# Prologue staging of the split, transposed activations: wider buffering, store tracking and the place of the first adjacency checks

A Trainium2 kernel in raw Bass, reviewed for correctness before it was run.

## The reference

~~~python
import numpy as np
import jax
import jax.numpy as jnp
def _softmax(x, axis=-1):
    return jax.nn.softmax(x, axis=axis)
def _gelu(x):
    return jax.nn.gelu(x, approximate=True)
def _silu(x):
    return jax.nn.silu(x)
def _sigmoid(x):
    return jax.nn.sigmoid(x)
def _layernorm(x, axis=-1, eps=1e-05):
    m = jnp.mean(x, axis=axis, keepdims=True)
    v = jnp.var(x, axis=axis, keepdims=True)
    return (x - m) / jnp.sqrt(v + eps)
def _scatter_add(tgt, idx, src, axis=0):
    return tgt.at[idx].add(src)
def _segment_sum(src, seg, n):
    return jax.ops.segment_sum(src, seg, n)
kernel_name = 'mk_adj_preln_d1_adj_r2_a1c786'
def setup_inputs(seed: int=0):
    np.random.seed(seed)
    _w = jnp.asarray
    def _rec_inputs():
        import jax
        import jax.numpy as jnp
        _gk = jax.random.key(seed)
        x = -0.0005207 + 1.001 * jax.random.normal(jax.random.fold_in(_gk, 1), (8, 1024, 64), jnp.float32)
        _a = jax.random.bernoulli(jax.random.fold_in(_gk, 2), 0.0078125, (8, 1024, 1024))
        adj = _a.astype(jnp.int32)
        return (x, adj)
    x, adj = _rec_inputs()
    def _L0_gnn_setup():
        import jax, jax.numpy as jnp
        import numpy as np
        B, M, D, H, NBT = (128, 128, 64, 8, 5)
        NEG_SLOPE = 0.2
        key = jax.random.key(seed)
        ks = jax.random.split(key, 10)
        s = 1.0 / np.sqrt(D)
        sp = 1.0 / np.sqrt(D * H)
        return {'atom_embeddings': jax.random.normal(ks[0], (B, M, D), dtype=jnp.float32), 'edges': jax.random.randint(ks[1], (B, M, M), 0, NBT, dtype=jnp.int32), 'Wq': jax.random.normal(ks[2], (D, D * H), dtype=jnp.float32) * s, 'bq': jnp.zeros((D * H,), dtype=jnp.float32), 'Wk': jax.random.normal(ks[3], (D, D * H), dtype=jnp.float32) * s, 'bk': jnp.zeros((D * H,), dtype=jnp.float32), 'Wv': jax.random.normal(ks[4], (D, D * H), dtype=jnp.float32) * s, 'bv': jnp.zeros((D * H,), dtype=jnp.float32), 'edge_bias': jax.random.normal(ks[5], (NBT, H), dtype=jnp.float32) * 0.1, 'Wp': jax.random.normal(ks[6], (D * H, D), dtype=jnp.float32) * sp, 'bp': jnp.zeros((D,), dtype=jnp.float32)}
    _L0_gnn_all = _L0_gnn_setup()
    _L0_gnn_in = {k: v for k, v in _L0_gnn_all.items() if k in ('Wq', 'bq', 'Wk', 'bk', 'Wv', 'bv', 'edge_bias', 'Wp', 'bp')}
    del _L0_gnn_all
    return {'x': x, 'adj': adj, 'L0_gnn_Wq': _L0_gnn_in['Wq'], 'L0_gnn_bq': _L0_gnn_in['bq'], 'L0_gnn_Wk': _L0_gnn_in['Wk'], 'L0_gnn_bk': _L0_gnn_in['bk'], 'L0_gnn_Wv': _L0_gnn_in['Wv'], 'L0_gnn_bv': _L0_gnn_in['bv'], 'L0_gnn_edge_bias': _L0_gnn_in['edge_bias'], 'L0_gnn_Wp': _L0_gnn_in['Wp'], 'L0_gnn_bp': _L0_gnn_in['bp']}
def reference(x, adj, L0_gnn_Wq, L0_gnn_bq, L0_gnn_Wk, L0_gnn_bk, L0_gnn_Wv, L0_gnn_bv, L0_gnn_edge_bias, L0_gnn_Wp, L0_gnn_bp):
    import jax
    import jax.numpy as jnp
    def _L0_gnn_ref(atom_embeddings, edges, Wq, bq, Wk, bk, Wv, bv, edge_bias, Wp, bp):
        import jax, jax.numpy as jnp
        import numpy as np
        B, M, D, H, NBT = (128, 128, 64, 8, 5)
        NEG_SLOPE = 0.2
        b, m, d = atom_embeddings.shape
        h = edge_bias.shape[1]
        q = (atom_embeddings @ Wq + bq).reshape(b, m, h, d)
        k = (atom_embeddings @ Wk + bk).reshape(b, m, h, d)
        v = (atom_embeddings @ Wv + bv).reshape(b, m, h, d)
        scale = 1.0 / jnp.sqrt(jnp.asarray(d, dtype=q.dtype))
        scores = jnp.einsum('bmhd,bnhd->bhmn', q, k) * scale
        scores = scores + jnp.transpose(edge_bias[edges], (0, 3, 1, 2))
        scores = jax.nn.leaky_relu(scores, NEG_SLOPE)
        mask = (edges > 0)[:, None, :, :]
        scores = jnp.where(mask, scores, jnp.asarray(-1000000000.0, dtype=scores.dtype))
        attn = jax.nn.softmax(scores, axis=-1)
        out = jnp.einsum('bhmn,bnhd->bmhd', attn, v).reshape(b, m, h * d)
        return out @ Wp + bp
    h = jnp.maximum(_layernorm(x, axis=-1), 0.0)
    x = x + _L0_gnn_ref(h, adj, L0_gnn_Wq, L0_gnn_bq, L0_gnn_Wk, L0_gnn_bk, L0_gnn_Wv, L0_gnn_bv, L0_gnn_edge_bias, L0_gnn_Wp, L0_gnn_bp)
    return x
_drawn_inputs = setup_inputs
def setup_inputs(seed=0):
    import zlib
    import numpy as np
    out = dict(_drawn_inputs(seed))
    spreads = {'L0_gnn_bq': (0.0, 0.8),
     'L0_gnn_bk': (0.0, 0.8),
     'L0_gnn_bv': (0.0, 0.1),
     'L0_gnn_bp': (0.0, 0.1)}
    factors = {'L0_gnn_edge_bias': 6.929}
    for name, (base, spread) in spreads.items():
        noise = np.random.default_rng([zlib.crc32(name.encode()), seed]).standard_normal(out[name].shape)
        drawn = base * np.exp(spread * noise) if base else spread * noise
        out[name] = jnp.asarray(drawn.astype(out[name].dtype))
    for name, factor in factors.items():
        out[name] = (out[name] * factor).astype(out[name].dtype)
    return out
~~~

## The kernel before

This version passed the check below.

Parts that the change does not touch are left out, as marked.

~~~python
from contextlib import ExitStack
import concourse.bass as bass
from concourse import mybir
ALU = mybir.AluOpType
ACT = mybir.ActivationFunctionType
AX_X = mybir.AxisListType.X
F32 = mybir.dt.float32
F32R = mybir.dt.float32r
BF16 = mybir.dt.bfloat16
I32 = mybir.dt.int32
P = 128
NEG = -(2.0 ** 100)
LEAST = -3.0e38
EPS = 1e-5
def preln_graph_attention(nc, x, adj, Wq, bq, Wk, bk, Wv, bv, edge_bias, Wp, bp, out):
    B, M, D = x.shape
    H = edge_bias.shape[1]
    assert (D, H, M % (8 * P)) == (64, 8, 0) and M == 1024
    TILES = B * M // P
    TPG = M // P
    MT = TPG // 2
    BLK = MT * P
    PAIRS = H // 2
    UNITS = 2 * H * MT
    QSCALE = 1.0 / 8.0
    A, Y, TURN, SUM, EXP = 3, 4, 5, 5, 6
    PV, DEN_INV, O_COPY, ROWS, NORM, ADD = 15, 18, 22, 24, 25, 26
    CONST = 22
    QT = 5
    TWO_IN = 2
    BETA = 54
# ... lines 32 to 36 left out
    with ExitStack() as ctx:
        def sb(name, shape, dt=F32):
            return ctx.enter_context(nc.sbuf_tensor(name, shape, dt))
        def sem(name):
            return ctx.enter_context(nc.semaphore(name))
# ... lines 42 to 77 left out
        hi_store = nc.dram_tensor("hi_store", (D, B * M), F32, kind="Internal").ap()
        lo_store = nc.dram_tensor("lo_store", (D, B * M), F32, kind="Internal").ap()
# ... lines 80 to 92 left out
        square_sum = temp[:, 3648:3712]
        row_sum = temp[:, 3392:3456]
        row_var = temp[:, 3456:3520]
        row_std = temp[:, 3520:3584]
        row_rstd = temp[:, 3584:3648]
        bank = [ctx.enter_context(nc.psum_tensor(f"bank{i}", [P, 1024 if i < 2 else 512], F32)) for i in range(6)]
        score_banks = bank[0:2]
        turn_banks = bank[2:4]
        o_bank = bank[4]
# ... lines 102 to 105 left out
        ident_ready = sem("ident_ready")
        ones_ready = sem("ones_ready")
        sums_ready = sem("sums_ready")
        centered = sem("centered")
# ... lines 110 to 122 left out
        h_turned = sem("h_turned")
        h_hi = sem("h_hi")
        h_lo = sem("h_lo")
        parts_stored = [sem(f"parts_stored{i}") for i in range(4)]
        parts_in = sem("parts_in")
        adj_landed = [sem(f"adj_landed{i}") for i in range(2)]
# ... lines 129 to 155 left out
        o_copied = sem("o_copied")
        o_rows = sem("o_rows")
        o_normed = sem("o_normed")
        res_added = sem("res_added")
        x_res_in = [sem(f"x_res_in{i}") for i in range(2)]
        out_done = [sem(f"out_done{i}") for i in range(2)]
        def graph_of(b, k):
            return (b, k) if k < UNITS else (b + 1, k - UNITS)
        def runs(b, k):
            return k >= 0 and not (isinstance(b, int) and b % B == B - 1 and k >= UNITS)
        def data(b, general):
            return b - B if general else b
        def every(k, lag, period):
            return (k - lag) // period if k >= lag and (k - lag) % period == 0 else None
        def later(count, least=1):
            return not isinstance(count, int) or count >= least
        ADDS = 1 + H
        BLOCKS = [*range(2 * B - 1, 3, -1), 0, 1, 2, 3]
        def slot_before(j):
            return max(i for i in range(j) if BLOCKS[i] % 4 == BLOCKS[j] % 4)
        def added_before(b, p):
            return ADDS * (2 * b + p // PAIRS) + 1 + 2 * (p % PAIRS)
        def v_batch(b, k):
            if isinstance(b, int) and b % B == 0 and k == 1:
                return 0
            if isinstance(b, int) and b % B == 0 and k < 0:
                return None
            i = (k + 2) // 4
            if (k + 2) % 4 or i % 16 >= 8 or not runs(b, k + 2):
                return None
            return i if i < 16 else i - 8
        def beta_graph(b, k):
            if isinstance(b, int) and b % B == 0 and k == 0:
                return b
            return b + 1 if k == BETA and runs(b, UNITS) else None
        block = ctx.enter_context(nc.Block())
        @block.sync
        def _(sp):
            sp.dma_start(x_all[:, 32:64, :], x_tiles[:, 32:64, :]).then_inc(x_in[1], 16)
            def load_adj(b, n, general=False):
                if later(TPG * b + n, 2):
                    sp.wait_ge(masks_ready, TPG * b + n - 1)
                    if not general:
                        sp.wait_ge(adj_checked, TPG * b + n - 1)
                src = adj_tiles[bass.ds(TPG * data(b, general) + n, 1)].rearrange("a p n -> (a p) n")
                sp.dma_start(adj_in[:, n % 2, :], src).then_inc(adj_landed[n % 2], 16)
            def load_x(b, half, general=False):
                sp.dma_start(x_res[:, half], x_blocks[bass.ds(2 * data(b, general) + half, 1)].rearrange("a p t d -> p (a t) d"))\
                    .then_inc(x_res_in[half], 16)
            def store_out(b, half, general):
                sp.wait_ge(res_added, ADDS * (2 * b + half + 1))
                sp.dma_start(out_blocks[bass.ds(2 * data(b, general) + half, 1)].rearrange("a p t d -> p (a t) d"), x_res[:, half])\
                    .then_inc(out_done[half], 16)
                sp.wait_ge(out_done[half], 16 * b + 16)
            sp.wait_ge(x_in[0], 16)
            for n in range(2):
                load_adj(0, n)
            for j in range(2 * B):
                sp.wait_ge(h_lo, j + 1)
                k = BLOCKS[j]
                cols = slice(BLK * (k % 4), BLK * (k % 4) + BLK)
                for part, store in ((h_twice_hi, hi_store), (h_twice_lo, lo_store)):
                    sp.dma_start(store[:, BLK * k:BLK * k + BLK], part[0:D, cols].bitcast(F32))\
                        .then_inc(parts_stored[k % 4], 16)
                if j in (3, 6):
                    load_adj(0, j // 3 + 1)
            for part, rows in ((h_twice_hi, slice(0, D)), (h_twice_lo, slice(D, P))):
                sp.dma_start(h_stack[rows, :].bitcast(F32), part[rows, 0:M].bitcast(F32)).then_inc(stack_in, 16)
            for i in range(4):
                sp.wait_ge(parts_stored[i], 32 * B // 2)
            for half in range(2):
                load_x(0, half)
            for n in range(4, TPG):
                load_adj(0, n)
            def load_parts(b, general):
                rows_of = data(b, general)
                for part, store in ((h_twice_hi, hi_store), (h_twice_lo, lo_store)):
                    for rows in (slice(0, D), slice(D, P)):
                        sp.dma_start(part[rows, bass.ds(M * (b % 2), M)].bitcast(F32),
                                     store[:, bass.ds(M * rows_of, M)]).then_inc(parts_in, 16)
            def load_stack(b, general):
                rows_of = data(b, general)
                for rows, store in ((slice(0, D), hi_store), (slice(D, P), lo_store)):
                    sp.dma_start(h_stack[rows, :].bitcast(F32), store[:, bass.ds(M * rows_of, M)]).then_inc(stack_in, 16)
            def graphs(start, general):
                with sp.Fori(start, start + B - 1) as b:
                    sp.wait_ge(scores_ready, UNITS * b + 1)
                    load_parts(b + 1, general)
                    sp.wait_ge(v_products, TPG * b + TPG)
                    load_stack(b + 1, general)
                    for n in range(TPG, TPG + 4):
                        load_adj(b, n, general)
                    store_out(b, 0, general)
                    load_x(b + 1, 0, general)
                    for n in range(TPG + 4, 2 * TPG):
                        load_adj(b, n, general)
                    store_out(b, 1, general)
                    load_x(b + 1, 1, general)
                for half in range(2):
                    store_out(start + B - 1, half, general)
            graphs(0, False)
            sp.wait_ge(kinds_known, 1)
            with sp.If(sp.value_load(other_kinds[0:1, 0:1]) > 0):
                sp.wait_ge(scores_ready, UNITS * B)
                load_parts(B, True)
                sp.wait_ge(v_products, TPG * B)
                load_stack(B, True)
                for half in range(2):
                    load_x(B, half, True)
                for n in range(TPG):
                    load_adj(B, n, True)
                graphs(B, True)
        @block.gpsimd
        def _(pool):
            nc.gpsimd.memset(ident[:, :], 0.0).then_inc(ident_zero, 1)
            pool.wait_ge(ident_zero, 1)
            nc.gpsimd.affine_select(out=ident[:, :], in_=ident[:, :], compare_op=ALU.not_equal, fill=1.0, base=0,
                                    pattern=[[-1, P]], channel_multiplier=1).then_inc(ident_ready, 1)
            nc.gpsimd.memset(ones, 1.0).then_inc(ones_ready, 1)
            nc.gpsimd.memset(minus_half[:, :], -0.5).then_inc(ones_ready, 1)
            def make_mask(b, n, general):
                pool.wait_ge(adj_landed[n % 2], 16 * (MT * b + n // 2 + 1))
                g, t = n // TPG, n % TPG
                if later(b + g, 1):
                    pool.wait_ge(scores_taken, UNITS * (b + g - 1) + UNITS // 2 if t < MT else UNITS * (b + g))
                pool.nop(nofuse=True)
                first, second, *ops = (4.0, 0.0, ALU.min, ALU.max) if general else (-1.0, -NEG, ALU.add, ALU.mult)
                nc.gpsimd.tensor_scalar(masks[:, t, :], adj_in[:, n % 2, :], first, second, *ops)\
                    .then_inc(masks_ready, 1)
# ... lines 285 to 327 left out
        def _(pe):
            pe.wait_ge(weights_in, 16 * 10)
            pe.wait_ge(ident_ready, 1)
            for src, dst, c0 in ((wq_in, turn_banks[0], 0), (wk_in, turn_banks[0], 256), (wv_in, turn_banks[1], 0)):
                for c in range(PAIRS):
                    last = pe.transpose(dst[:, c0 + D * c:c0 + D * c + D], src[:, P * c:P * c + P], ident[0:D, 0:D])
            last.then_inc(w_turned, 1)
            pe.wait_ge(wT_ready, 3)
            pe.wait_ge(ones_ready, 1)
            pe.wait_ge(bias_products, PAIRS)
            for a in range(2):
                rows = slice(D * a, D * a + D)
                first, second = score_banks[a][:, 0:512], score_banks[a][:, 512:1024]
                for c in range(PAIRS):
                    pe.matmul(first[0:D, D * c:D * c + D], wqT[rows, c, :], wkT[rows, c, :], start=True, stop=True)
                    pe.matmul(first[0:D, 256 + c:257 + c], wqT[rows, c, :], bk_col[rows, c:c + 1], start=True, stop=True)
                    pe.matmul(second[0:D, D * c:D * c + D], wvT[rows, c, :], wp_in[rows, c, :], start=True, stop=True)
                    pe.matmul(second[rows, 256 + c:257 + c], wkT[rows, c, :], bq_col[rows, c:c + 1],
                              start=True, stop=True)
                sums = (o_bank, misc)[a][:, 0:PAIRS]
                pe.matmul(sums, ones[rows, :], bqk[rows, :], start=True, stop=False)
                last = pe.matmul(sums, ones[0:1, :], eb_row[:, a, :], start=False, stop=True)
            last.then_inc(fold_ready, 1)
            for c in range(PAIRS):
                pe.matmul(turn_banks[0][:, 0:D], ones, wp_bv[:, c, :], start=(c == 0), stop=False)
            pe.matmul(turn_banks[0][:, 0:D], ones[0:1, :], bp_row, start=False, stop=True).then_inc(fold_ready, 1)
            pe.wait_ge(folded, 6)
            def turn_h(j):
                k = BLOCKS[j]
                pe.wait_ge(h_twice_ready, 1 + (k < B))
                if j >= 4:
                    pe.wait_ge(h_lo, slot_before(j) + 1)
                dst = score_banks[k % 4 // 2][:, 512 * (k % 2):512 * (k % 2) + 512]
                for t in range(MT):
                    last = pe.transpose(dst[:, P * t:P * t + P],
                                        h_doubled[:, MT * k + t].rearrange("p a d -> p (a d)"), ident[:, :])
                last.then_inc(h_turned, 1)
            for j in range(2 * B):
                turn_h(j)
            def scores(b, k):
                u = UNITS * b + k
                gb, kk = graph_of(b, k)
                p, a, mt = kk // 8, kk // MT % 2, kk % MT
                if kk % MT == 0:
                    pe.wait_ge(q_lo, 4 * PAIRS * b + k // MT + 1)
                if later(u, 2):
                    pe.wait_ge(scores_taken, u - 1)
                for j in range(2):
                    dst = score_banks[k % 2][:, 512 * j:512 * j + 512]
                    stat = qt[:, p % 2, a, P * mt:P * mt + P]
                    keys = bass.ds(M * (gb % 2) + 512 * j, 512)
                    pe.matmul(dst, stat, h_twice_hi[:, keys], start=True, stop=False)
                    last = pe.matmul(dst, stat, h_twice_lo[:, keys], start=False, stop=True)
                last.then_inc(scores_ready, 1)
            def free_misc(b, k):
                for past in range(k - 1, k - 24, -1):
                    if every(past, ROWS, 8) is not None and runs(b, past - ROWS):
                        return pe.wait_ge(o_normed, 2 * PAIRS * b + every(past, ROWS, 8) + 1)
                    if isinstance(b, int) and (b, past) == (B - 1, BETA):
                        return pe.wait_ge(check_ready, 2)
                    if beta_graph(b, past) is not None:
                        return pe.wait_ge(beta_ready, 2 * beta_graph(b, past) + 2)
                    if v_batch(b, past) is not None:
                        return pe.wait_ge(v_copied, TPG * b + v_batch(b, past) + 1)
                    if (past + QT) % 8 == 0 and runs(b, past + QT):
                        return pe.wait_ge(q_lo, 2 * (2 * PAIRS * b + (past + QT) // 8) + 2)
            def project_q(b, k):
                gb, kk = graph_of(b, k)
                half, c = kk // (UNITS // 2), kk // 8 % PAIRS
                if k == UNITS:
                    pe.wait_ge(parts_in, 64 * b + 64)
                for i, part in enumerate((h_twice_hi, h_twice_lo)):
                    last = pe.matmul(misc[:, :], g_parts[:, P * c:P * c + P],
                                     part[:, bass.ds(M * (gb % 2) + BLK * half, BLK)], start=(i == 0), stop=(i == 1))
                last.then_inc(q_products, 1)
            def project_v(b, i):
                heads = slice(256 * (i % TPG // 4), 256 * (i % TPG // 4) + 256)
                if i % TPG == 0:
                    pe.wait_ge(stack_in, 32 * (b + i // TPG) + 32)
                for j in range(2):
                    dst = misc[:, 256 * j:256 * j + 256]
                    keys = slice(P * (i % 4 * 2 + j), P * (i % 4 * 2 + j) + P)
                    pe.matmul(dst, h_stack[:, keys], vp_hi[:, heads], start=True, stop=False)
                    last = pe.matmul(dst, h_stack[:, keys], vp_lo[:, heads], start=False, stop=True)
                last.then_inc(v_products, 1)
            def project_beta(g):
# ... lines 414 to 428 left out
            def weigh_v(b, p, s):
                if s == 0:
# ... lines 431 to 433 left out
                    if p % (2 * PAIRS) < PAIRS:
                        pe.wait_ge(v_copied, TPG * (b + p // (2 * PAIRS)) + 4 * (p % PAIRS // 2) + 4)
                for t in range(s if s <= TWO_IN else s + 1, s + 1 if s < TWO_IN else s + 2):
                    for a in range(2):
                        last = pe.matmul(o_bank[D * a:D * a + D, :], vproj[:, t, p % PAIRS, D * a:D * a + D],
# ... lines 439 to 441 left out
            def step(b, k):
# ... lines 443 to 468 left out
                if runs(b, k - TURN):
                    turn_y(b, k - TURN)
            pe.wait_ge(h_lo, 2 * B - 2)
            def graphs(start):
                project_q(start, 0)
# ... lines 474 to 488 left out
        def _(act):
            for dst, src in ((wq_in, Wq), (wk_in, Wk), (wv_in, Wv),
                             (wp_in, Wp.rearrange("(c p) d -> p c d", p=P))):
                act.dma_start(dst, src).then_inc(weights_in, 16)
            for dst, src in ((bq_col, bq), (bk_col, bk), (bv_col, bv)):
                with nc.allow_non_contiguous_dma(reason="three vectors of 512"):
                    act.dma_start(dst, src.rearrange("(c p) -> p c", p=P)).then_inc(weights_in, 16)
            act.dma_start(bp_row, bp.rearrange("(a d) -> a d", a=1)).then_inc(weights_in, 16)
            act.dma_start(temp[0:1, 2896:2904], edge_bias[1:2, :]).then_inc(weights_in, 16)
            act.dma_start(kind_bias[:, :, :].rearrange("p k h -> p (k h)"),
                          edge_bias.rearrange("(a k) h -> a (k h)", a=1).to_broadcast([P, 5 * H])).then_inc(weights_in, 16)
            act.dma_start(x_all[:, 0:32, :], x_tiles[:, 0:32, :]).then_inc(x_in[0], 16)
            def check_adj(b, n):
                i = TPG * b + n
                act.wait_ge(adj_landed[n % 2], 16 * (MT * b + n // 2 + 1))
                if later(i, 1):
                    act.wait_ge(adj_checked, i)
                nc.scalar.activation(exp_unused[:, :], adj_in[:, n % 2, :], ACT.Square, bias=minus_half[:, :],
                                     accum_out=adj_check[:, bass.ds(i, 1)]).then_inc(adj_checked, 1)
            for i in (1, 0):
                t = slice(32 * i, 32 * i + 32)
                act.wait_ge(centered, 2 - i)
                nc.scalar.activation(x_sq[:, t, :], x_all[:, t, :], ACT.Square).then_inc(squares_ready, 1)
                if i == 1:
                    act.wait_ge(w_turned, 1)
                    for dst, src in ((wqT, turn_banks[0][:, 0:256]), (wkT, turn_banks[0][:, 256:512]),
                                     (wvT, turn_banks[1][:, 0:256])):
                        nc.scalar.activation(dst, src.rearrange("p (c d) -> p c d", d=D), ACT.Copy)\
                            .then_inc(wT_ready, 1)
            for i in (1, 0):
                t = slice(32 * i, 32 * i + 32)
                act.wait_ge(var_ready, 2 - i)
                nc.scalar.activation(row_std[:, t], row_var[:, t], ACT.Sqrt).then_inc(std_ready, 1)
            act.wait_ge(ones_ready, 2)
            for n in range(2):
                check_adj(0, n)
            act.wait_ge(fold_ready, 1)
            g_hi = g_parts[0:D, :].rearrange("p (c a d) -> p a c d", a=2, d=D)
            for a in range(2):
                first, second = score_banks[a][:, 0:512], score_banks[a][:, 512:1024]
                nc.scalar.activation(g_hi[:, a], first[0:D, 0:256].rearrange("p (c d) -> p c d", d=D),
                                     ACT.Copy, scale=QSCALE).then_inc(hi_weights, 1)
                for rows in (slice(0, D), slice(D, P)):
                    nc.scalar.activation(u_twice[rows, 0:H].rearrange("p (c a) -> p a c", a=2)[:, a],
                                         first[0:D, 256:260], ACT.Copy, scale=QSCALE).then_inc(hi_weights, 1)
                    nc.scalar.activation(vp_hi[rows, :].rearrange("p (c a d) -> p a c d", a=2, d=D)[:, a],
                                         second[0:D, 0:256].rearrange("p (c d) -> p c d", d=D), ACT.Copy)\
                        .then_inc(hi_weights, 1)
            for n, i in enumerate((1, 0)):
                act.wait_ge(h_ready, n + 1)
                t = slice(32 * i, 32 * i + 32)
                nc.scalar.activation(h_doubled[:, t, 1, :], h_doubled[:, t, 0, :], ACT.Copy).then_inc(h_twice_ready, 1)
            for j in range(2 * B):
                k = BLOCKS[j]
                act.wait_ge(h_turned, j + 1)
                if j >= 4:
                    act.wait_ge(parts_stored[k % 4], 32 * (j // 4))
                nc.scalar.activation(h_twice_hi[:, BLK * (k % 4):BLK * (k % 4) + BLK],
                                     score_banks[k % 4 // 2][:, 512 * (k % 2):512 * (k % 2) + 512], ACT.Copy)\
                    .then_inc(h_hi, 1)
            def q_hi_parts(b, k):
                c = k // 8 % PAIRS
                act.wait_ge(q_products, 2 * PAIRS * b + k // 8 + 1)
                for a in range(2):
                    rows = slice(D * a, D * a + D)
                    nc.scalar.activation(qt[0:D, k // 8 % 2, a, :], misc[rows, :], ACT.Identity,
                                         bias=q_bias[rows, c:c + 1]).then_inc(q_hi, 1)
            def copy_v(b, i):
                c, t = i % TPG // 4 * 2, i % 4 * 2
                act.wait_ge(v_products, TPG * b + i + 1)
                if later(TPG * b + i, TPG):
                    act.wait_ge(pv_done, 2 * PAIRS * (b + i // TPG - 1) + PAIRS + c + 2)
                nc.scalar.activation(vproj[:, t:t + 2, c:c + 2, :],
                                     misc[:, :].rearrange("p (t c d) -> p t c d", t=2, c=2), ACT.Copy)\
                    .then_inc(v_copied, 1)
            def exp(b, k):
                u = UNITS * b + k
                p, a, mt = k // 8, k // MT % 2, k % MT
# ... lines 567 to 573 left out
            def sum_exp(b, k, general):
# ... lines 575 to 580 left out
                if not general:
                    checks = 4 + (k + SUM - 2) // 8
                    act.wait_ge(adj_checked, TPG * b + (checks if runs(b, UNITS) else min(checks, TPG)))
                act.wait_ge(y_ready, u + 1)
                nc.scalar.activation(exp_unused[:, :], w[:, k % 8, :], ACT.Exp, scale=0.8,
                                     accum_out=den[:, p % 2, mt, a:a + 1]).then_inc(den_sums, 1)
            def step(b, k, general):
                if runs(b, k - EXP):
                    exp(b, k - EXP)
                if (k + QT) % 8 == 0 and runs(b, k + QT):
                    q_hi_parts(b, k + QT)
                i = v_batch(b, k)
                if i is not None:
                    copy_v(b, i)
                if runs(b, k - SUM):
                    sum_exp(b, k - SUM, general)
                n = (k + 23) // 8
                if not general and k >= 9 and k % 8 == 1 and runs(b, UNITS * (n // TPG)):
                    act.wait_ge(den_sums, UNITS * b + k - SUM + 1)
                    check_adj(b, n)
            act.wait_ge(folded, 6)
            def graphs(start, general):
                q_hi_parts(start, 0)
                if not general:
                    for n in (2, 3):
                        check_adj(start, n)
                for k in range(K0):
                    step(start, k, general)
                with act.Fori(start, start + B - 1) as b:
                    for k in range(K0, K0 + UNITS):
                        step(b, k, general)
                for k in range(K0, K0 + UNITS):
                    step(start + B - 1, k, general)
            graphs(0, False)
            act.wait_ge(kinds_known, 1)
            with act.If(act.value_load(other_kinds[0:1, 0:1]) > 0):
                graphs(B, True)
        @block.vector
        def _(dve):
            halves = {i: slice(32 * i, 32 * i + 32) for i in (1, 0)}
            def center(i):
                t = halves[i]
                dve.wait_ge(x_in[i], 16)
                nc.vector.tensor_reduce(row_sum[:, t], x_all[:, t, :], AX_X, ALU.add).then_inc(sums_ready, 1)
                dve.wait_ge(sums_ready, 2 - i)
# ... lines 626 to 629 left out
            for kind in range(2, 5):
                nc.vector.tensor_tensor(kind_bias[:, kind, :], kind_bias[:, kind, :], kind_bias[:, 1, :], ALU.subtract)
            nc.vector.scalar_tensor_tensor(bqk, bq_col, QSCALE, bk_col, ALU.mult, ALU.mult)
            for c in range(PAIRS):
# ... lines 634 to 642 left out
            def lo_weights():
                dve.wait_ge(fold_ready, 2)
                dve.wait_ge(hi_weights, 10)
                both = slice(0, D), slice(D, P)
                for a in range(2):
                    first, second = score_banks[a][:, 0:512], score_banks[a][:, 512:1024]
                    g_hi, g_lo = (g_parts[rows, :].rearrange("p (c a d) -> p a c d", a=2, d=D)[:, a] for rows in both)
                    nc.vector.scalar_tensor_tensor(g_lo, first[0:D, 0:256].rearrange("p (c d) -> p c d", d=D),
                                                   QSCALE, g_hi.bitcast(F32), ALU.mult, ALU.subtract)
                    for rows in both:
                        hi, lo = (part[rows, :].rearrange("p (c a d) -> p a c d", a=2, d=D)[:, a]
                                  for part in (vp_hi, vp_lo))
                        nc.vector.tensor_tensor(lo, second[0:D, 0:256].rearrange("p (c d) -> p c d", d=D),
                                                hi.bitcast(F32), ALU.subtract)
                        hi, lo = (u_twice[rows, H * i:H * i + H].rearrange("p (c a) -> p a c", a=2)[:, a]
                                  for i in range(2))
                        nc.vector.scalar_tensor_tensor(lo, first[0:D, 256:260], QSCALE, hi.bitcast(F32),
                                                       ALU.mult, ALU.subtract).then_inc(folded, 1)
                    rows = both[a]
                    nc.vector.tensor_scalar(q_bias[rows, :], second[rows, 256:260], QSCALE, None, ALU.mult)
                    nc.vector.tensor_copy(head_const[:, :].rearrange("p (c a) -> p a c", a=2)[:, a],
                                          (o_bank, misc)[a][:, 0:PAIRS])
                nc.vector.tensor_copy(out_const[:, :], turn_banks[0][:, 0:D]).then_inc(folded, 2)
            for i, t in halves.items():
                dve.wait_ge(std_ready, 2 - i)
                nc.vector.reciprocal(row_rstd[:, t], row_std[:, t]).then_inc(rstd_ready, 1)
                dve.wait_ge(rstd_ready, 2 - i)
                nc.vector.scalar_tensor_tensor(h_doubled[:, t, 0, :], x_all[:, t, :], 0.0,
                                               row_rstd[:, t].unsqueeze(2).to_broadcast([P, 32, D]),
                                               ALU.max, ALU.mult).then_inc(h_ready, 1)
                if i == 1:
                    lo_weights()
            for j in range(2 * B):
                k = BLOCKS[j]
                dve.wait_ge(h_hi, j + 1)
                cols = slice(BLK * (k % 4), BLK * (k % 4) + BLK)
                nc.vector.tensor_tensor(h_twice_lo[:, cols], score_banks[k % 4 // 2][:, 512 * (k % 2):512 * (k % 2) + 512],
                                        h_twice_hi[:, cols].bitcast(F32), ALU.subtract).then_inc(h_lo, 1)
            def add_beta(g, general):
                parts = misc[:, 0:2 * H * TPG].rearrange("p (t i h) -> p i h t", i=2, h=H)
                dve.wait_ge(beta_products, g + 1)
                consts = head_const[:, :].unsqueeze(2).to_broadcast([P, H, MT])
                for half in range(2):
                    dst = beta[:, bass.ds(UNITS * data(g, general) + UNITS // 2 * half, UNITS // 2)].rearrange("p (h t) -> p h t", h=H)
                    t = slice(MT * half, MT * half + MT)
                    nc.vector.tensor_tensor(dst, parts[:, 0, :, t], consts, ALU.add).then_inc(beta_parts, 1)
                    dve.wait_ge(beta_parts, 2 * g + half + 1)
                    nc.vector.tensor_tensor(dst, parts[:, 1, :, t], dst, ALU.add).then_inc(beta_ready, 1)
            def q_lo_part(b, k, a):
                c = k // 8 % PAIRS
                rows = slice(D * a, D * a + D)
                dve.wait_ge(q_hi, 2 * (2 * PAIRS * b + k // 8) + a + 1)
                nc.vector.scalar_tensor_tensor(qt[D:P, k // 8 % 2, a, :], misc[rows, :], q_bias[rows, c:c + 1],
                                               qt[0:D, k // 8 % 2, a, :].bitcast(F32), ALU.add, ALU.subtract)\
                    .then_inc(q_lo, 1)
            def kind_biases(b, k, t):
# ... lines 699 to 702 left out
                for i, kind in enumerate((2, 3, 4)):
                    if later(n + 2 * i, 1):
                        dve.wait_ge(kind_steps, n + 2 * i + 1 if i else n)
                    nc.vector.tensor_scalar(share, masks[:, t, :], float(kind), kind_bias[:, kind, head:head + 1],
                                            ALU.is_equal, ALU.mult).then_inc(kind_steps, 1)
# ... lines 708 to 710 left out
            def take_scores(b, k, general):
# ... lines 712 to 721 left out
                dve.nop(nofuse=True)
                nc.vector.tensor_tensor_reduce(w[:, k % 8, :], score_banks[k % 2][:, :],
                                               w[:, k % 8, :] if general else masks[:, t, :], 0.25, LEAST,
                                               ALU.add, ALU.max, wmax[:, k % 8:k % 8 + 1]).then_inc(scores_taken, 1)
            def step(b, k, general):
                two = k % 2 == 0 and runs(b, k - 2)
                n = UNITS // 2 * b + k // 2 - 1
                cols = slice((k - 2) % 8, (k - 2) % 8 + 2)
                beta_two = beta[:, bass.ds(UNITS * data(b, general) + k - 2, 2)] if two else None
                if two:
                    if k % UNITS == 2:
                        dve.wait_ge(beta_ready, 2 * (b + k // UNITS) + 2)
                    dve.wait_ge(scores_taken, UNITS * b + k)
                    nc.vector.scalar_tensor_tensor(shift_neg[:, cols], wmax[:, cols], -5.0, beta_two,
                                                   ALU.mult, ALU.subtract).then_inc(neg_ready, 1)
                if runs(b, k):
                    take_scores(b, k, general)
                if two:
                    dve.wait_ge(neg_ready, n + 1)
                    nc.vector.scalar_tensor_tensor(shift[:, cols], wmax[:, cols], -1.0, shift_neg[:, cols],
                                                   ALU.mult, ALU.min).then_inc(shift_ready, 1)
                if runs(b, k - Y):
                    i = (k - Y) % 8
                    dve.wait_ge(a_ready, UNITS * b + k - Y + 1)
                    nc.vector.scalar_tensor_tensor(w[:, i, :], w[:, i, :], shift[:, i:i + 1], a_line[:, i % 2, :],
                                                   ALU.add, ALU.max).then_inc(y_ready, 1)
                p = every(k, O_COPY, 8)
                if p is not None and runs(b, k - O_COPY):
# ... lines 750 to 753 left out
                if two:
                    dve.wait_ge(shift_ready, n + 1)
                    nc.vector.tensor_tensor(a_bias[:, cols], shift[:, cols], beta_two, ALU.add)\
                        .then_inc(a_bias_ready, 1)
                for a in range(2):
# ... lines 759 to 764 left out
                if isinstance(b, int) and b == B - 1:
                    if k == 40:
                        dve.wait_ge(adj_checked, TILES)
                        nc.vector.tensor_reduce(check_max[:, :], adj_check[:, :], AX_X, ALU.max).then_inc(check_ready, 1)
                    if k == BETA + 1:
                        dve.wait_ge(check_turned, 1)
                        nc.vector.tensor_reduce(check_top[:, :], misc[0:1, 0:P], AX_X, ALU.max).then_inc(check_ready, 1)
                        dve.wait_ge(check_ready, 2)
                        nc.vector.tensor_scalar(other_kinds[:, :], check_top[:, :], M / 4.0, None, ALU.is_gt)\
# ... lines 774 to 805 left out
_INS = ["x", "adj", "L0_gnn_Wq", "L0_gnn_bq", "L0_gnn_Wk", "L0_gnn_bk", "L0_gnn_Wv", "L0_gnn_bv",
        "L0_gnn_edge_bias", "L0_gnn_Wp", "L0_gnn_bp"]
def kernel(**inputs):
# ... lines 809 to 814 left out
    for name in _INS:
        a = _np.ascontiguousarray(inputs[name])
        arrays[f"in_{name}_dram"] = a
        args.append(nc.dram_tensor(f"in_{name}_dram", a.shape, _mybir.dt.from_np(a.dtype), kind="ExternalInput").ap())
    shape = tuple(inputs["x"].shape)
    out = nc.dram_tensor("out_0_dram", shape, _mybir.dt.float32, kind="ExternalOutput").ap()
# ... lines 821 to 824 left out
~~~

## The change

The prologue turns 16 blocks of normalised activations, splits each into a high and a low float32r part, and stores both to DRAM. The change gives each of the 12 blocks that only pass through its own staging place, in `w` and in `temp`, which the main loop does not need yet. PE, ACT and DVE can then run through all blocks without waiting for a store to free a slot. Two late waits on `parts_stored` protect `w` and `temp` before the main loop uses them, and the first two adjacency checks move behind the work on the critical path.

~~~diff
--- before.py
+++ after.py
@@ -170,10 +170,16 @@
         def later(count, least=1):
             return not isinstance(count, int) or count >= least
         ADDS = 1 + H
         BLOCKS = [*range(2 * B - 1, 3, -1), 0, 1, 2, 3]
-        def slot_before(j):
-            return max(i for i in range(j) if BLOCKS[i] % 4 == BLOCKS[j] % 4)
+        def parts_of(j):
+            k = BLOCKS[j]
+            if k < 4:
+                return h_twice_hi[:, BLK * k:BLK * k + BLK], h_twice_lo[:, BLK * k:BLK * k + BLK]
+            place = w[:, (j + 4) % 8, :] if j < 8 else temp[:, 4096 + M * (j - 8):4096 + M * (j - 7)]
+            return place[:, 0:BLK].bitcast(F32R), place[:, BLK:2 * BLK].bitcast(F32R)
+        def turn_bank(j):
+            return score_banks[j % 4 // 2][:, 512 * (j % 2):512 * (j % 2) + 512]
         def added_before(b, p):
             return ADDS * (2 * b + p // PAIRS) + 1 + 2 * (p % PAIRS)
         def v_batch(b, k):
             if isinstance(b, int) and b % B == 0 and k == 1:
@@ -212,14 +218,13 @@
                 load_adj(0, n)
             for j in range(2 * B):
                 sp.wait_ge(h_lo, j + 1)
                 k = BLOCKS[j]
-                cols = slice(BLK * (k % 4), BLK * (k % 4) + BLK)
-                for part, store in ((h_twice_hi, hi_store), (h_twice_lo, lo_store)):
-                    sp.dma_start(store[:, BLK * k:BLK * k + BLK], part[0:D, cols].bitcast(F32))\
-                        .then_inc(parts_stored[k % 4], 16)
-                if j in (3, 6):
-                    load_adj(0, j // 3 + 1)
+                for part, store in zip(parts_of(j), (hi_store, lo_store)):
+                    sp.dma_start(store[:, BLK * k:BLK * k + BLK], part[0:D].bitcast(F32))\
+                        .then_inc(parts_stored[j % 4], 16)
+                if j in (7, 11):
+                    load_adj(0, j // 4 + 1)
             for part, rows in ((h_twice_hi, slice(0, D)), (h_twice_lo, slice(D, P))):
                 sp.dma_start(h_stack[rows, :].bitcast(F32), part[rows, 0:M].bitcast(F32)).then_inc(stack_in, 16)
             for i in range(4):
                 sp.wait_ge(parts_stored[i], 32 * B // 2)
@@ -355,10 +360,10 @@
             def turn_h(j):
                 k = BLOCKS[j]
                 pe.wait_ge(h_twice_ready, 1 + (k < B))
                 if j >= 4:
-                    pe.wait_ge(h_lo, slot_before(j) + 1)
-                dst = score_banks[k % 4 // 2][:, 512 * (k % 2):512 * (k % 2) + 512]
+                    pe.wait_ge(h_lo, j - 3)
+                dst = turn_bank(j)
                 for t in range(MT):
                     last = pe.transpose(dst[:, P * t:P * t + P],
                                         h_doubled[:, MT * k + t].rearrange("p a d -> p (a d)"), ident[:, :])
                 last.then_inc(h_turned, 1)
@@ -518,11 +523,8 @@
             for i in (1, 0):
                 t = slice(32 * i, 32 * i + 32)
                 act.wait_ge(var_ready, 2 - i)
                 nc.scalar.activation(row_std[:, t], row_var[:, t], ACT.Sqrt).then_inc(std_ready, 1)
-            act.wait_ge(ones_ready, 2)
-            for n in range(2):
-                check_adj(0, n)
             act.wait_ge(fold_ready, 1)
             g_hi = g_parts[0:D, :].rearrange("p (c a d) -> p a c d", a=2, d=D)
             for a in range(2):
                 first, second = score_banks[a][:, 0:512], score_banks[a][:, 512:1024]
@@ -537,16 +539,14 @@
             for n, i in enumerate((1, 0)):
                 act.wait_ge(h_ready, n + 1)
                 t = slice(32 * i, 32 * i + 32)
                 nc.scalar.activation(h_doubled[:, t, 1, :], h_doubled[:, t, 0, :], ACT.Copy).then_inc(h_twice_ready, 1)
+                act.wait_ge(ones_ready, 2)
+                check_adj(0, n)
             for j in range(2 * B):
                 k = BLOCKS[j]
                 act.wait_ge(h_turned, j + 1)
-                if j >= 4:
-                    act.wait_ge(parts_stored[k % 4], 32 * (j // 4))
-                nc.scalar.activation(h_twice_hi[:, BLK * (k % 4):BLK * (k % 4) + BLK],
-                                     score_banks[k % 4 // 2][:, 512 * (k % 2):512 * (k % 2) + 512], ACT.Copy)\
-                    .then_inc(h_hi, 1)
+                nc.scalar.activation(parts_of(j)[0], turn_bank(j), ACT.Copy).then_inc(h_hi, 1)
             def q_hi_parts(b, k):
                 c = k // 8 % PAIRS
                 act.wait_ge(q_products, 2 * PAIRS * b + k // 8 + 1)
                 for a in range(2):
@@ -603,8 +603,10 @@
                 q_hi_parts(start, 0)
                 if not general:
                     for n in (2, 3):
                         check_adj(start, n)
+                    for i in range(4):
+                        act.wait_ge(parts_stored[i], 3 * 32)
                 for k in range(K0):
                     step(start, k, general)
                 with act.Fori(start, start + B - 1) as b:
                     for k in range(K0, K0 + UNITS):
@@ -674,11 +676,12 @@
                     lo_weights()
             for j in range(2 * B):
                 k = BLOCKS[j]
                 dve.wait_ge(h_hi, j + 1)
-                cols = slice(BLK * (k % 4), BLK * (k % 4) + BLK)
-                nc.vector.tensor_tensor(h_twice_lo[:, cols], score_banks[k % 4 // 2][:, 512 * (k % 2):512 * (k % 2) + 512],
-                                        h_twice_hi[:, cols].bitcast(F32), ALU.subtract).then_inc(h_lo, 1)
+                hi, lo = parts_of(j)
+                nc.vector.tensor_tensor(lo, turn_bank(j), hi.bitcast(F32), ALU.subtract).then_inc(h_lo, 1)
+            for i in range(4):
+                dve.wait_ge(parts_stored[i], 2 * 32)
             def add_beta(g, general):
                 parts = misc[:, 0:2 * H * TPG].rearrange("p (t i h) -> p i h t", i=2, h=H)
                 dve.wait_ge(beta_products, g + 1)
                 consts = head_const[:, :].unsqueeze(2).to_broadcast([P, H, MT])
~~~

## The check

The check is the build for the chip, then a run in the instruction-level simulator with its race detector on. The run must end, and the outputs must be finite and agree with the reference within bounds. The ways it can end:

A. it passes
B. a data race: two accesses to the same memory (SBUF, PSUM or DRAM) that nothing orders, a PSUM bank conflict among them
C. a semaphore race: a wait that different increments can meet, or an increment or clear that is not ordered with a wait and can change what the wait sees
D. deadlock or hang: instructions wait on each other for ever, whether the build finds the cycle, the simulator stops, or the run times out
E. NaN or inf turns up in an output or on the way
F. wrong values: finite, but they differ from the reference by more than the check allows
G. a read of memory that was never written or still holds another tile's data, or an access out of bounds
H. the build refuses the kernel: no space, an operand or instruction that the hardware rules do not allow, or a check of the builder such as low-precision accumulation
I. the chip stops the program with an error

## The review, before the run

Numbers: B = 8, UNITS = 64, 16 blocks, BLK = 512. `BLOCKS` is 15..4, then 0..3.

**Staging places.** For j = 0..7, `w[:, (j + 4) % 8, :]` gives slots 4..7, 0..3. For j = 8..11, `temp` columns 4096..8191 are used. For j = 12..15, the final `h_twice` columns are used. No two j share a place, so dropping ACT's wait inside the loop is sound within the loop. The width and aliases of `temp` lie in lines not shown.

**PSUM.** `turn_bank(j)` has period four. PE waits `h_lo >= j - 3`, which is DVE finishing block j-4. DVE's read follows ACT's through `h_hi`, so both readers are done. Blocks 12..15 use the same banks as before, so the `h_lo >= 14` wait before `graphs` still covers bank 0. `q_lo` covers bank 1, because DVE reaches it after the whole loop. Safe.

**Moved checks.** `check_adj(0, n)` still precedes the block loop on ACT and still waits `ones_ready` and `adj_landed`. SP now asks for `adj_checked` 1 and 2 after j = 7 and j = 11. ACT no longer waits for SP inside the loop, so no cycle arises there. The stores of j = 7 are issued before `load_adj(0, 2)`, so DVE's count of 64 is reachable. The stores of j = 11 likewise precede `load_adj(0, 3)`.

**Totals.** Each `parts_stored[i]` receives blocks i, i+4, i+8 and i+12, two DMAs of 16 each, for a total of 128. SP's final wait for `32 * B // 2` = 128 is exact. It also orders the later DRAM reads.

**Intermediate waits on `parts_stored`.** This is the place that deserves the least trust. Formerly ACT ran `act.wait_ge(parts_stored[k % 4], 32 * (j // 4))` before refilling a slot. Only one hi/lo pair could be in flight per semaphore, and each threshold equalled everything issued on it so far. That wait is gone.

SP now waits only for `h_lo >= j + 1` before each pair. Nothing makes pair j+4 wait for pair j to complete. The adjacency waits at j = 7 and 11 concern masks and checks, not stores.

DVE then runs `dve.wait_ge(parts_stored[i], 2 * 32)`, meaning "blocks i and i+4 are stored". By then it has produced all 16 blocks, so SP may have issued all eight DMAs on that semaphore. For i = 0 they belong to j = 0, 4, 8 and 12. The value 64 can come from j = 0 and 4, or from j = 0 and 8, or from any mixture of partial completions.

If j = 8 supplies the count, the j = 4 store may still be reading `w[:, 0, :]`. The first `take_scores` then overwrites that slot. ACT's `act.wait_ge(parts_stored[i], 3 * 32)` has the same defect: block i+12 can supply increments meant for block i+8, whose source is in `temp`.

Issue order on SP's queue does not repair this. The Trainium skill's page "DMA: Bandwidth & Descriptors" says completion is not FIFO per issuing engine, and that a later DMA on a shared semaphore can fill an earlier one's count. The rest of the kernel respects that: `adj_landed`, `x_res_in` and `out_done` are split by slot, and the visible DMA waits ask for all that can have been issued.

A repair would be separate semaphores for the `w` stores, the `temp` stores and the final blocks, each waited at its full total. Otherwise both waits could ask for 128.

**Shapes and numerics.** Each place holds 512 high and 512 low columns, and the stores take partitions 0..63. If `w` and `temp` are float32, the bitcasts keep the sizes. The arithmetic of the split is unchanged. Each staged part is written before it is read.

**Residual doubt.** A detector that treats one issuing queue's increments as ordered would let this pass. A detector could also report the overwrite of `w` as a memory race. Hidden aliases of `temp` add a little risk.

Chances: A 23%, B 12%, C 55%, D 2%, E 1%, F 2%, G 2%, H 2%, I 1%.

Forecast: C.

## The result

The version failed with a semaphore race.

~~~text
SemaphoreRace: DVE (I-12819) waits for semaphore $124 parts_stored0 >= 64, which can be met by SP (I-57) (incremented it to 16), SP (I-58) (incremented it to 32), SP (I-69) (incremented it to 48), SP (I-70) (incremented it to 64) and also by SP (I-58) (incremented it to 32), SP (I-69) (incremented it to 48), SP (I-70) (incremented it to 64), SP (I-84) (incremented it to 80): on hardware the wait may pass after either.
~~~

## The repair

A later version passed the same check. Against the failing version:

~~~diff
--- before.py
+++ after.py
@@ -215,25 +215,25 @@
                 sp.wait_ge(out_done[half], 16 * b + 16)
             sp.wait_ge(x_in[0], 16)
             for n in range(2):
                 load_adj(0, n)
             for j in range(2 * B):
                 sp.wait_ge(h_lo, j + 1)
                 k = BLOCKS[j]
                 for part, store in zip(parts_of(j), (hi_store, lo_store)):
                     sp.dma_start(store[:, BLK * k:BLK * k + BLK], part[0:D].bitcast(F32))\
-                        .then_inc(parts_stored[j % 4], 16)
+                        .then_inc(parts_stored[j // 4], 16)
                 if j in (7, 11):
                     load_adj(0, j // 4 + 1)
             for part, rows in ((h_twice_hi, slice(0, D)), (h_twice_lo, slice(D, P))):
                 sp.dma_start(h_stack[rows, :].bitcast(F32), part[rows, 0:M].bitcast(F32)).then_inc(stack_in, 16)
             for i in range(4):
-                sp.wait_ge(parts_stored[i], 32 * B // 2)
+                sp.wait_ge(parts_stored[i], 4 * 32)
             for half in range(2):
                 load_x(0, half)
             for n in range(4, TPG):
                 load_adj(0, n)
             def load_parts(b, general):
                 rows_of = data(b, general)
                 for part, store in ((h_twice_hi, hi_store), (h_twice_lo, lo_store)):
                     for rows in (slice(0, D), slice(D, P)):
                         sp.dma_start(part[rows, bass.ds(M * (b % 2), M)].bitcast(F32),
@@ -598,20 +598,19 @@
                 if not general and k >= 9 and k % 8 == 1 and runs(b, UNITS * (n // TPG)):
                     act.wait_ge(den_sums, UNITS * b + k - SUM + 1)
                     check_adj(b, n)
             act.wait_ge(folded, 6)
             def graphs(start, general):
                 q_hi_parts(start, 0)
                 if not general:
                     for n in (2, 3):
                         check_adj(start, n)
-                    for i in range(4):
-                        act.wait_ge(parts_stored[i], 3 * 32)
+                    act.wait_ge(parts_stored[2], 4 * 32)
                 for k in range(K0):
                     step(start, k, general)
                 with act.Fori(start, start + B - 1) as b:
                     for k in range(K0, K0 + UNITS):
                         step(b, k, general)
                 for k in range(K0, K0 + UNITS):
                     step(start + B - 1, k, general)
             graphs(0, False)
             act.wait_ge(kinds_known, 1)
@@ -673,20 +672,20 @@
                                                row_rstd[:, t].unsqueeze(2).to_broadcast([P, 32, D]),
                                                ALU.max, ALU.mult).then_inc(h_ready, 1)
                 if i == 1:
                     lo_weights()
             for j in range(2 * B):
                 k = BLOCKS[j]
                 dve.wait_ge(h_hi, j + 1)
                 hi, lo = parts_of(j)
                 nc.vector.tensor_tensor(lo, turn_bank(j), hi.bitcast(F32), ALU.subtract).then_inc(h_lo, 1)
-            for i in range(4):
-                dve.wait_ge(parts_stored[i], 2 * 32)
+            for i in range(2):
+                dve.wait_ge(parts_stored[i], 4 * 32)
             def add_beta(g, general):
                 parts = misc[:, 0:2 * H * TPG].rearrange("p (t i h) -> p i h t", i=2, h=H)
                 dve.wait_ge(beta_products, g + 1)
                 consts = head_const[:, :].unsqueeze(2).to_broadcast([P, H, MT])
                 for half in range(2):
                     dst = beta[:, bass.ds(UNITS * data(g, general) + UNITS // 2 * half, UNITS // 2)].rearrange("p (h t) -> p h t", h=H)
                     t = slice(MT * half, MT * half + MT)
                     nc.vector.tensor_tensor(dst, parts[:, 0, :, t], consts, ALU.add).then_inc(beta_parts, 1)
                     dve.wait_ge(beta_parts, 2 * g + half + 1)
~~~

## Which parts matter

Each of these was run through the same check:

- only the part of the repair at lines 224 to 224 (from `.then_inc(parts_stored[j % 4], 16)`) of the failing version: failed with a semaphore race, as before
- only the part of the repair at lines 230 to 230 (from `sp.wait_ge(parts_stored[i], 32 * B // 2)`) of the failing version: failed with a semaphore race, as before
- only the part of the repair at lines 607 to 608 (from `for i in range(4):`) of the failing version: failed with a semaphore race, as before
- only the part of the repair at lines 682 to 683 (from `for i in range(4):`) of the failing version: passed the check

## Why

The fault is DVE's new wait after the block loop: `dve.wait_ge(parts_stored[i], 2 * 32)` for `i in range(4)`. In the failing version the stores increment `parts_stored[j % 4]`, so `parts_stored[0]` collects blocks j = 0, 4, 8 and 12. Each block adds two DMAs of 16, for a total of 128. The wait means "j = 0 and j = 4 are stored", but 64 is only half of what can be in flight on that semaphore.

The message can be counted out. Each SP trip issues one wait and two DMAs, so trips are three instructions apart.

- I-57 and I-58 take the semaphore to 16 and 32, so they are j = 0. I-69 and I-70 are then j = 4.
- Trip j = 7 holds I-78 and I-79. `load_adj(0, 2)` adds two waits and one DMA, I-80 to I-82.
- I-83 is the wait of j = 8, and I-84 is its high store.

The tool's second set is I-58, I-69, I-70 and I-84. That is 64 increments with j = 0's high store still outstanding, and its source is `w[:, 4, :]`. Other mixtures can leave j = 4 outstanding, whose source `w[:, 0, :]` is the first slot that `take_scores` overwrites.

The old code did not have this. ACT's `act.wait_ge(parts_stored[k % 4], 32 * (j // 4))` asked for everything issued so far on the semaphore, and the next pair could only be issued after ACT had passed it and DVE had made the new block's low part. The change removed that hold and added waits with partial thresholds.

The runs of parts decide what matters.

- DVE's wait alone (`range(2)`, `4 * 32`) passed. Now 128 is the total, so only one set of increments can meet it.
- The new index `j // 4` alone failed. With it, 64 is half of blocks 0..3 on `parts_stored[0]`, still ambiguous.
- SP's line alone failed. `32 * B // 2` is already 128, so it changes no number.
- ACT's lines alone failed, since DVE's wait stays as it was.

The full repair is a cure. With `j // 4`, semaphores 0 and 1 hold exactly blocks 0..7, the ones in `w`, and semaphore 2 holds blocks 8..11, the ones in `temp`. Each is awaited at its total by the engine whose wait was meant to guard that memory.

The DVE-only version covers less directly. With `j % 4` it counts blocks 0, 1, 4, 5, 8, 9, 12 and 13, but not 2, 3, 6 and 7. Blocks 4 and 5 fill slots 0 and 1, whose first masks were loaded before any store. Slots 2 and 3 use masks that probably depend on `load_adj(0, 2)` and `load_adj(0, 3)`, issued after the stores of j = 7 and j = 11; the wait in `take_scores` is left out. The Trainium skill's "DMA: Bandwidth & Descriptors" says that on one queue of one engine a later completion implies an earlier descriptor has finished reading. That may be why the detector found no memory race there.

The same page may explain why ACT's partial `3 * 32` drew no objection: ACT first runs `check_adj(start, n)` for n = 2 and 3, which waits for those loads. Neither the checker's rule nor its reason for passing ACT's wait is shown. The staging places, `turn_bank` and the moved checks are not named in the message, and the repair leaves them unchanged.

## On a chip

Harm is possible: some SDMA engines can post increments for j = 8 while a slower one is still reading j = 4 from `w[:, 0, :]`, and DVE could then overwrite that slot, so that wrong data reaches `hi_store` or `lo_store`. This rests on the code and on the skill page "DMA: Bandwidth & Descriptors", which measured stale data when DMAs in flight shared a semaphore. How often the work between the wait and `take_scores` would hide it is not run.

## The review in hindsight

The forecast and the cause were right. The deciding step was to compare the threshold with all that can be issued: "By then it has produced all 16 blocks, so SP may have issued all eight DMAs on that semaphore", against a wait for 64. It also saw that the removed ACT wait had kept every earlier threshold equal to the amount issued. Its repairs, separate semaphores at full totals or waits for 128, point the same way as the repair that passed.

One statement was too strong: that ACT's `3 * 32` wait "has the same defect". The run that changed only DVE's wait kept ACT's lines and passed, so the check does not object to them there. The review looked at SP's waits at j = 7 and 11 ("concern masks and checks, not stores") and placed the loads after the stores of j = 7 and j = 11, but did not ask what the completion of those loads tells an engine that waits for it. ACT waits for those loads in `check_adj(start, n)` just before its `parts_stored` waits, while DVE has no such wait ahead of its own. That difference could be read from the code, and it sets the DVE wait, which the review did name first, apart from ACT's.

## What to carry to other kernels

When a change removes a wait that throttled DMAs, recount every threshold on their semaphore against all increments that may now be issued, not against those the wait is meant for. A threshold below that total is ambiguous unless the later DMAs are issued only after the earlier ones complete, or something the waiter has already observed settles the earlier DMAs. Group DMAs on semaphores by the memory whose reuse they guard, and wait for each group's full total; regrouping alone, with the partial threshold kept, failed here.
